# Normalised multi-threshold sign activations, five-basis binary-filter 3x3 convolution, residual add

A Trainium2 kernel in raw Bass, and a series of changes to it. Each change is traced through the code, then its result is given.

The kernel processes 32 images as 16 pairs, in a loop of three trips of four steps followed by four unrolled steps, after a prologue that fits five sign filters to the weights. For each pair Tensor transposes `x_nat` into PSUM, Scalar copies it to `x_ch`, and Vector with one gathering matmul and a Scalar square root turns it into per-channel moments and thresholds. Scalar writes three sign activations into `signs`; Vector sums their high parts and Pool their low parts into `s_even`, and sync-queue DMAs make the shifted copy `s_odd`. Tensor convolves into two PSUM banks, Scalar scales the result, Tensor transposes it back, and Vector adds `y_const` and `x_nat` into `y_nat`, which is stored in two halves. Counting semaphores such as `signed`, `x_copied`, `thr_ready` and `y_added` order everything between engines, and `vec` orders dependent Vector instructions.

## The inputs

The reference program's inputs, by name, type and shape:

~~~text
x: float32 [32, 56, 56, 32]
L0_conv_W: float32 [3, 3, 32, 32]
L0_conv_beta: float32 [3]
L0_conv_v: float32 [3]
L0_conv_bias: float32 [3]
~~~

## The kernel

This version passes the check below.

~~~python
from contextlib import ExitStack
import concourse.bass as bass
from concourse import mybir
FP32 = mybir.dt.float32
FP16 = mybir.dt.float16
ALU = mybir.AluOpType
ACT = mybir.ActivationFunctionType
AX = mybir.AxisListType
IMAGES, H, W, C = 32, 56, 56, 32
TAPS = 3
N_ACT = 3
M_FIL = 5
PAIRS = IMAGES // 2
ROWS = 2 * H
G = 4
BLOCKS = W // G
POS = BLOCKS * ROWS
HP = H + 2
BLK = 2 * HP
CHUNKS = 4
CB = [4, 4, 4, 2]
CO = [4, 4, 4, 3]
BANK = 512
UNROLL = 4
AHEAD = 3
GRID = 2.0 ** 9
LO_SCALE = 2.0 ** 10
W_SCALE = 2.0 ** 10
ROUND = 1.5 * 2.0 ** 23
GN_EPS = 1e-5
GC = C // 2
GP = GC * (M_FIL + 1)
def preact_conv_kernel(nc, x, w, beta, v, bias, out):
    ctx = ExitStack()
    with ctx:
        def sb(name, shape, dt=FP32):
            return ctx.enter_context(nc.sbuf_tensor(name, shape, dt))
        def ps(name, shape):
            return ctx.enter_context(nc.psum_tensor(name, shape, FP32))
        def sem(name):
            return ctx.enter_context(nc.semaphore(name))
        x_nat = [sb(f"x_nat{i}", [ROWS, W * C]) for i in range(UNROLL)]
        y_nat = [sb(f"y_nat{i}", [ROWS, W * C]) for i in range(2)]
        x_ch = [sb(f"x_ch{i}", [128, 2, BLOCKS, H]) for i in range(2)]
        signs = [sb(f"signs{i}", [128, N_ACT, BLOCKS, 2, H], FP16) for i in range(2)]
        part1 = sb("part1", [128, POS], FP16)
        part2 = sb("part2", [128, POS], FP16)
        part3 = sb("part3", [128, POS], FP16)
        part4 = sb("part4", [128, POS], FP16)
        half_hi = sb("half_hi", [128, POS], FP16)
        s_even = [sb(f"s_even{i}", [128, 2, BLOCKS * BLK], FP16) for i in range(2)]
        s_odd = [sb(f"s_odd{i}", [128, 2, (BLOCKS + 1) * BLK], FP16) for i in range(2)]
        y_ch = [sb(f"y_ch{i}", [128, 4 * ROWS]) for i in range(2)]
        raw_stats = [sb(f"raw_stats{i}", [128, 2, 2, 6]) for i in range(2)]
        lane_stats = [sb(f"lane_stats{i}", [128, 2, 3]) for i in range(2)]
        spread_stats = [sb(f"spread_stats{i}", [128, G, 6]) for i in range(2)]
        moments = [sb(f"moments{i}", [128, 2, 2]) for i in range(2)]
        var_eps = sb("var_eps", [128, 2])
        root = sb("root", [128, 2])
        inv_root = sb("inv_root", [128, 2])
        twice_dev = sb("twice_dev", [128, 2])
        neg_thr = [sb(f"neg_thr{i}", [128, N_ACT, 2]) for i in range(2)]
        ident = sb("ident", [128, 128])
        own_group = sb("own_group", [128, G])
        same_ch = sb("same_ch", [128, G, C])
        same_ch_row = sb("same_ch_row", [128, C])
        wait_carrier = sb("wait_carrier", [128, 2, 2])
        opening = sb("opening", [128, 8])
        ones = sb("ones", [128, 128])
        eps_col = sb("eps_col", [128, 1])
        params = sb("params", [128, 3, N_ACT])
        magn = sb("magn", [128, N_ACT])
        pick = sb("pick", [128, 2, N_ACT])
        order = sb("order", [128, 2, N_ACT])
        tmp = sb("tmp", [128, 9, N_ACT])
        ratio_hi = sb("ratio_hi", [128, 2])
        ratio_lo = sb("ratio_lo", [128, 2])
        w_raw = sb("w_raw", [128, TAPS, 2, C])
        filt = sb("filt", [128, TAPS, 2, C, M_FIL + 1])
        gram_prod = sb("gram_prod", [GP, M_FIL + 1, GC])
        w_stat = sb("w_stat", [128, 16])
        w_bias = sb("w_bias", [128, M_FIL])
        gram_lane = sb("gram_lane", [GP, M_FIL + 1])
        gram_spread = sb("gram_spread", [GP, M_FIL, M_FIL + 1])
        own_filter = sb("own_filter", [GP, M_FIL])
        same_col = sb("same_col", [GP, GC])
        gram = sb("gram", [128, M_FIL, M_FIL + 1])
        outer = sb("outer", [128, M_FIL, M_FIL + 1])
        neg_row = sb("neg_row", [128, M_FIL, M_FIL + 1])
        alpha = sb("alpha", [128, M_FIL])
        inv = sb("inv", [128, M_FIL])
        size = sb("size", [128, 3])
        w_eff = sb("w_eff", [128, TAPS, 2, C])
        w_mm = sb("w_mm", [128, 3, TAPS, 2, C], FP16)
        y_scale = sb("y_scale", [128, 1])
        y_const = sb("y_const", [128, 1])
        x_ps = [ps(f"x_ps{i}", [128, BANK]) for i in range(2)]
        conv_ps = [ps(f"conv_ps{i}", [128, BANK]) for i in range(2)]
        y_ps = [ps(f"y_ps{i}", [128, BANK]) for i in range(2)]
        stat_ps = ps("stat_ps", [128, BANK])
        w_ps = ps("w_ps", [128, BANK])
        x_loaded = [sem(f"x_loaded{i}") for i in range(UNROLL)]
        x_transposed = sem("x_transposed")
        x_copied = [sem(f"x_copied{i}") for i in range(2)]
        lanes_ready = sem("lanes_ready")
        gathered = sem("gathered")
        moments_ready = sem("moments_ready")
        root_ready = sem("root_ready")
        thr_ready = sem("thr_ready")
        signed = sem("signed")
        hi_made, lo_made = sem("hi_made"), sem("lo_made")
        shifted_hi = [sem(f"shifted_hi{i}") for i in range(2)]
        shifted_lo = [sem(f"shifted_lo{i}") for i in range(2)]
        conv_done = sem("conv_done")
        y_scaled = [sem(f"y_scaled{i}") for i in range(2)]
        y_transposed = sem("y_transposed")
        y_added = [sem(f"y_added{i}") for i in range(2)]
        y_stored = [sem(f"y_stored{i}") for i in range(2)]
        ident_zero, ident_ready = sem("ident_zero"), sem("ident_ready")
        same_ch_ready = sem("same_ch_ready")
        pads_ready = sem("pads_ready")
        ratios_ready = sem("ratios_ready")
        params_loaded = sem("params_loaded")
        bias_loaded = sem("bias_loaded")
        w_loaded = sem("w_loaded")
        consts_ready = sem("consts_ready")
        w_lane_stats = sem("w_lane_stats")
        w_summed = sem("w_summed")
        w_var_ready = sem("w_var_ready")
        w_root_ready = sem("w_root_ready")
        w_bias_ready = sem("w_bias_ready")
        w_signed = sem("w_signed")
        w_copied = sem("w_copied")
        corners_zero = sem("corners_zero")
        gram_made = sem("gram_made")
        gram_lanes = sem("gram_lanes")
        gram_summed = sem("gram_summed")
        w_ready = sem("w_ready")
        out_terms_ready = sem("out_terms_ready")
        vec = sem("vec")
        lo_parts = sem("lo_parts")
        x_pairs = x.rearrange("(n a) h w c -> n (a h) (w c)", a=2)
        out_pairs = out.rearrange("(n a) h w c -> n (a h) (w c)", a=2)
        OPEN = 1
        def place(j, k, depth):
            return k % depth, (UNROLL // depth) * j + k // depth
        def stages(k0):
            return dict(load=k0 + UNROLL < PAIRS and k0 >= 0, bring=k0 + AHEAD < PAIRS,
                        stats=0 <= k0 + 2 < PAIRS, weigh=0 <= k0 + 1 < PAIRS, conv=k0 >= 0)
        HALF = C * 31
        LOOP = 3
        FULL = dict(load=True, bring=True, stats=True, weigh=True, conv=True)
        def main_steps(eng, step):
            with eng.Fori(0, LOOP) as j:
                for k in range(UNROLL):
                    step(j, k, **FULL)
            for k in range(UNROLL):
                step(LOOP, k, **stages(UNROLL * LOOP + k))
        def load_filter(eng, o):
            eng.dma_start(w_raw[C * o:C * (o + TAPS), :, o, :], w.rearrange("a k i o -> (k i) a o"))\
                .then_inc(w_loaded, 16)
        block = ctx.enter_context(nc.Block())
        @block.sync
        def _(sp):
            load_filter(sp, 0)
            for k in range(UNROLL):
                sp.dma_start(x_nat[k][:], x_pairs[k]).then_inc(x_loaded[k], 16)
            sp.dma_start(params[:, 2, :], bias.partition_broadcast(128)).then_inc(bias_loaded, 16)
            def step(j, k, load, bring, stats, weigh, conv):
                if weigh:
                    b, uses = place(j, k + 1, 2)
                    for part, made, shifted in ((0, hi_made, shifted_hi), (1, lo_made, shifted_lo)):
                        sp.wait_ge(made, 4 * j + k + 2)
                        sp.dma_start(s_odd[b][0:64, part, BLK:], s_even[b][64:128, part, :])\
                            .then_inc(shifted[b], 16)
                        sp.dma_start(s_odd[b][64:128, part, 0:BLOCKS * BLK], s_even[b][0:64, part, :])\
                            .then_inc(shifted[b], 16)
                if conv:
                    b, uses = place(j, k, 2)
                    sp.wait_ge(y_added[1], OPEN + 2 * (4 * j + k) + 1)
                    sp.dma_start(out_pairs[4 * j + k][:, 0:HALF], y_nat[b][:, 0:HALF]).then_inc(y_stored[b], 16)
                    sp.wait_ge(y_added[1], OPEN + 2 * (4 * j + k + 1))
                    if load:
                        s, _ = place(j, k, UNROLL)
                        sp.dma_start(x_nat[s][:], x_pairs[4 * j + k + UNROLL]).then_inc(x_loaded[s], 16)
                    sp.dma_start(out_pairs[4 * j + k][:, HALF:], y_nat[b][:, HALF:]).then_inc(y_stored[b], 16)
            step(0, -1, **stages(-1))
            main_steps(sp, step)
            for b in range(2):
                sp.wait_ge(y_stored[b], 16 * (OPEN + PAIRS))
        @block.gpsimd
        def _(pool):
            for i, p in enumerate((beta, v)):
                pool.dma_start(params[:, i, :], p.partition_broadcast(128)).then_inc(params_loaded, 16)
            pool.memset(ident[:], 0.0).then_inc(ident_zero, 1)
            pool.wait_ge(ident_zero, 1)
            pool.affine_select(out=ident[:], in_=ident[:], compare_op=ALU.not_equal, fill=1.0, base=0,
                               pattern=[[-1, 128]], channel_multiplier=1).then_inc(ident_ready, 1)
            for i, (s, n) in enumerate([(conv_done, 1), (y_transposed, 1), (y_scaled[0], 1), (y_scaled[1], 1),
                                        (y_added[0], 1), (y_added[1], 1), (y_stored[0], 16), (y_stored[1], 16)]):
                pool.memset(opening[:, i:i + 1], 0.0).then_inc(s, n)
            for b in range(2):
                edge = s_even[b][:].rearrange("p s (r h) -> p (s r) h", h=HP)
                pool.memset(edge[:, :, 0], 0.0).then_inc(pads_ready, 1)
                pool.memset(edge[:, :, HP - 1], 0.0).then_inc(pads_ready, 1)
                pool.memset(s_odd[b][:, :, 0:BLK], 0.0).then_inc(pads_ready, 1)
                pool.memset(s_odd[b][:, :, BLOCKS * BLK:], 0.0).then_inc(pads_ready, 1)
            pool.wait_ge(w_loaded, 32)
            pool.tensor_copy(filt[0:96, :, 0, :, M_FIL], w_raw[0:96, :, 0, :]).then_inc(w_copied, 1)
            pool.wait_ge(w_copied, 1)
            pool.wait_ge(w_signed, M_FIL)
            pool.memset(filt[0:C, :, 1, :, 0:M_FIL], 0.0).then_inc(corners_zero, 1)
            pool.memset(filt[3 * C:4 * C, :, 0, :, 0:M_FIL], 0.0).then_inc(corners_zero, 1)
            pool.wait_ge(corners_zero, 2)
            pool.wait_ge(ratios_ready, 1)
            def step(j, k, load, bring, stats, weigh, conv):
                if not weigh:
                    return
                r = 4 * j + k + 1
                b, _ = place(j, k + 1, 2)
                if conv:
                    pool.wait_ge(lo_made, r)
                    pool.wait_ge(conv_done, OPEN + CHUNKS * (r - 1))
                else:
                    pool.wait_ge(pads_ready, 8)
                for n, part in ((1, part3), (2, part4)):
                    pool.wait_ge(signed, 6 * r + 2 * n)
                    pool.tensor_tensor(wait_carrier[:, n - 1, :], ratio_lo[:], ratio_lo[:], ALU.add)
                    pool.tensor_scalar(part[:], signs[b][:, n].rearrange("p i a h -> p (i a h)"),
                                       ratio_lo[:, n - 1:n], 1.0, ALU.mult, ALU.mult).then_inc(lo_parts, 1)
                pool.wait_ge(lo_parts, 2 * (r + 1))
                pool.tensor_tensor(s_even[b][:, 1, :].rearrange("p (r h) -> p r h", h=HP)[:, :, 1:1 + H],
                                   part3[:].rearrange("p (r h) -> p r h", h=H),
                                   part4[:].rearrange("p (r h) -> p r h", h=H), ALU.add).then_inc(lo_made, 1)
            step(0, -1, **stages(-1))
            main_steps(pool, step)
        @block.scalar
        def _(act):
            load_filter(act, 1)
            def copy_in(j, k, c):
                q = k + AHEAD
                b, _ = place(j, q, 2)
                if c == 0 and not (isinstance(j, int) and 4 * j + q < 2):
                    act.wait_ge(signed, 6 * (4 * j + q - 1))
                act.wait_ge(x_transposed, CHUNKS * (4 * j + q) + c + 1)
                n = CB[c]
                act.activation(x_ch[b][:, :, 4 * c:4 * c + n, :].rearrange("p a i h -> p i a h"),
                               x_ps[c % 2][:, 0:n * ROWS].rearrange("p (i a h) -> p i a h", a=2, h=H),
                               ACT.Copy).then_inc(x_copied[c % 2], 1)
            def sign(j, k, n, a):
                b, _ = place(j, k, 2)
                act.activation(signs[b][:, n, :, a, :], x_ch[b][:, a], ACT.Sign,
                               bias=neg_thr[b][:, n, a:a + 1]).then_inc(signed, 1)
            def take_root(j, k):
                b, _ = place(j, k + 2, 2)
                act.wait_ge(moments_ready, 2 * (4 * j + k + 3))
                act.activation(root[:], moments[b][:, :, 1], ACT.Sqrt, bias=eps_col[:]).then_inc(root_ready, 1)
            def scale_out(j, k, c):
                b = c % 2
                act.wait_ge(conv_done, OPEN + CHUNKS * (4 * j + k) + c + 1)
                act.wait_ge(y_transposed, OPEN + CHUNKS * (4 * j + k) + c - 1 if c else
                            OPEN + CHUNKS * (4 * j + k))
                n = CB[c] * ROWS
                if CO[c] > CB[c]:
                    act.activation(y_ch[b][0:C, n:n + ROWS], conv_ps[b][0:C, n:n + ROWS], ACT.Copy,
                                   scale=y_scale[0:C, :])
                act.activation(y_ch[b][:, 0:n], conv_ps[b][:, 0:n], ACT.Copy,
                               scale=y_scale[:]).then_inc(y_scaled[b], 1)
            def step(j, k, load, bring, stats, weigh, conv):
                if weigh:
                    sign(j, k + 1, 2, 1)
                    sign(j, k + 1, 0, 0)
                if conv:
                    scale_out(j, k, 0)
                if weigh:
                    sign(j, k + 1, 0, 1)
                if conv:
                    scale_out(j, k, 1)
                if stats:
                    take_root(j, k)
                if bring:
                    copy_in(j, k, 0)
                if stats:
                    act.wait_ge(thr_ready, 3 * (4 * j + k + 3))
                    if not (isinstance(j, int) and 4 * j + k < 0):
                        act.wait_ge(hi_made, 4 * j + k + 1)
                        act.wait_ge(lo_made, 4 * j + k + 1)
                    sign(j, k + 2, 1, 0)
                if conv:
                    scale_out(j, k, 2)
                if bring:
                    copy_in(j, k, 1)
                if stats:
                    sign(j, k + 2, 1, 1)
                if conv:
                    scale_out(j, k, 3)
                if bring:
                    copy_in(j, k, 2)
                    copy_in(j, k, 3)
                if stats:
                    sign(j, k + 2, 2, 0)
            act.wait_ge(w_var_ready, 1)
            act.activation(w_stat[:, 5:6], w_stat[:, 4:5], ACT.Sqrt).then_inc(w_root_ready, 1)
            for c in range(CHUNKS):
                copy_in(0, -3, c)
            act.wait_ge(w_bias_ready, M_FIL)
            for m in range(M_FIL):
                act.activation(filt[:, :, :, :, m], w_raw[:], ACT.Sign, bias=w_bias[:, m:m + 1]).then_inc(w_signed, 1)
            copy_in(0, -2, 0)
            copy_in(0, -2, 1)
            act.wait_ge(consts_ready, 1)
            take_root(0, -2)
            copy_in(0, -2, 2)
            copy_in(0, -2, 3)
            act.wait_ge(thr_ready, 3)
            for n, a in ((1, 0), (1, 1), (2, 0), (2, 1), (0, 0), (0, 1)):
                sign(0, 0, n, a)
            take_root(0, -1)
            for c in range(CHUNKS):
                copy_in(0, -1, c)
            act.wait_ge(thr_ready, 6)
            for n, a in ((1, 0), (1, 1), (2, 0)):
                sign(0, 1, n, a)
            act.wait_ge(out_terms_ready, 1)
            main_steps(act, step)
        @block.vector
        def _(dve):
            done = {"n": 0, "base": 0}
            def mark(ins):
                ins.then_inc(vec, 1)
                done["n"] += 1
            def count():
                return done["n"]
            def settle(n=None):
                dve.wait_ge(vec, done["base"] + (done["n"] if n is None else n))
            def link(ins):
                mark(ins)
                settle()
            tt, ts, stt = nc.vector.tensor_tensor, nc.vector.tensor_scalar, nc.vector.scalar_tensor_tensor
            nc.vector.memset(w_raw[0:C, :, 1, :], 0.0)
            nc.vector.memset(w_raw[3 * C:4 * C, :, 0, :], 0.0)
            for i in range(2):
                mark(nc.vector.memset(lane_stats[i][:], 1.0))
            nc.vector.memset(ones[:], 1.0)
            nc.vector.memset(eps_col[:], GN_EPS).then_inc(consts_ready, 1)
            def masks():
                dve.wait_ge(ident_ready, 1)
                mark(nc.vector.reduce_sum(own_group[:], ident[:].rearrange("p (g c) -> p g c", g=G), axis=AX.X))
                mark(nc.vector.reduce_sum(same_ch_row[:], ident[:].rearrange("p (g c) -> p c g", g=G), axis=AX.X))
                n = count()
                col = ident[0:GP, 0:GP].rearrange("p (c m) -> p m c", c=GC)
                mark(nc.vector.reduce_sum(own_filter[:], col[:, 0:M_FIL], axis=AX.X))
                mark(nc.vector.reduce_sum(same_col[:], col.rearrange("p m c -> p c m"), axis=AX.X))
                settle(n)
                nc.vector.tensor_copy(same_ch[:], same_ch_row[:].unsqueeze(1).broadcast_to([128, G, C]))\
                    .then_inc(same_ch_ready, 1)
            def filter_lanes():
                dve.wait_ge(w_loaded, 32)
                link(nc.vector.bn_stats(w_stat[0:96, 6:12], w_raw[0:96, :, 0, :]))
                link(nc.vector.bn_aggr(w_stat[0:96, 0:2], w_stat[0:96, 6:12]))
                link(tt(w_stat[0:96, 2:3], w_stat[0:96, 0:1], w_stat[0:96, 0:1], ALU.mult))
                tt(w_stat[0:96, 1:2], w_stat[0:96, 1:2], w_stat[0:96, 2:3], ALU.add).then_inc(w_lane_stats, 1)
            def filter_var():
                dve.wait_ge(w_summed, 1)
                link(ts(w_stat[:, 12:14], w_ps[:, 0:2], 1.0 / 96, None, ALU.mult))
                link(tt(w_stat[:, 3:4], w_stat[:, 12:13], w_stat[:, 12:13], ALU.mult))
                tt(w_stat[:, 4:5], w_stat[:, 13:14], w_stat[:, 3:4], ALU.subtract).then_inc(w_var_ready, 1)
            def filter_bias():
                dve.wait_ge(w_root_ready, 1)
                dve.wait_ge(w_var_ready, 1)
                link(nc.vector.reciprocal(w_stat[:, 14:15], w_stat[:, 5:6]))
                link(tt(w_stat[:, 14:15], w_stat[:, 14:15], w_stat[:, 4:5], ALU.mult))
                link(tt(w_stat[:, 15:16], w_stat[:, 14:15], w_stat[:, 5:6], ALU.add))
                for m in range(M_FIL):
                    u = -1.0 + m * 2.0 / (M_FIL - 1)
                    stt(w_bias[:, m:m + 1], w_stat[:, 15:16], 0.5 * u, w_stat[:, 12:13],
                        ALU.mult, ALU.subtract).then_inc(w_bias_ready, 1)
            def order_beta():
                link(stt(magn[:], params[:, 0, :], -1.0, params[:, 0, :], ALU.mult, ALU.max))
                mark(nc.vector.tensor_copy(tmp[:, 1, :], params[:, 0, :]))
                mark(ts(tmp[:, 2, :], params[:, 1, :], 0.5, 0.5, ALU.subtract, ALU.mult))
                mark(tt(tmp[:, 0, 1:2], magn[:, 1:2], magn[:, 2:3], ALU.is_ge))
                link(tt(tmp[:, 0, 0:1], magn[:, 1:2], magn[:, 2:3], ALU.max))
                link(tt(pick[:, 0, 0:1], magn[:, 0:1], tmp[:, 0, 0:1], ALU.is_ge))
                link(ts(pick[:, 1, 0:1], pick[:, 0, 0:1], -1.0, 1.0, ALU.mult, ALU.add))
                link(tt(pick[:, 0, 1:2], tmp[:, 0, 1:2], pick[:, 1, 0:1], ALU.mult))
                link(tt(pick[:, 0, 2:3], pick[:, 1, 0:1], pick[:, 0, 1:2], ALU.subtract))
                link(ts(pick[:, 1, 1:3], pick[:, 0, 1:3], -1.0, 1.0, ALU.mult, ALU.add))
                src = tmp[:, 1:3, :]
                mark(tt(tmp[:, 3:5, :], src, pick[:, 0:1, :].broadcast_to([128, 2, N_ACT]), ALU.mult))
                mark(tt(tmp[:, 5:7, 0:2], src[:, :, 1:3], pick[:, 1:2, 1:3].broadcast_to([128, 2, 2]), ALU.mult))
                link(tt(tmp[:, 7:9, 0:2], src[:, :, 0:1].broadcast_to([128, 2, 2]),
                        pick[:, 0:1, 1:3].broadcast_to([128, 2, 2]), ALU.mult))
                mark(nc.vector.reduce_sum(order[:, :, 0], tmp[:, 3:5, :], axis=AX.X))
                link(tt(order[:, :, 1:3], tmp[:, 5:7, 0:2], tmp[:, 7:9, 0:2], ALU.add))
            def split_ratios():
                link(ts(tmp[:, 5, 0:1], order[:, 0, 0:1], 0.0, None, ALU.is_equal))
                link(tt(tmp[:, 5, 1:2], tmp[:, 5, 0:1], order[:, 0, 0:1], ALU.add))
                link(nc.vector.reciprocal(tmp[:, 5, 2:3], tmp[:, 5, 1:2]))
                link(ts(tmp[:, 6, 0:2], order[:, 0, 1:3], tmp[:, 5, 2:3], None, ALU.mult))
                link(ts(tmp[:, 7, 0:2], tmp[:, 6, 0:2], GRID, ROUND, ALU.mult, ALU.add))
                link(ts(ratio_hi[:], tmp[:, 7, 0:2], ROUND, 1.0 / GRID, ALU.subtract, ALU.mult))
                link(tt(tmp[:, 3, 0:2], tmp[:, 6, 0:2], ratio_hi[:], ALU.subtract))
                ts(ratio_lo[:], tmp[:, 3, 0:2], LO_SCALE, None, ALU.mult).then_inc(ratios_ready, 1)
            def filter_gram():
                dve.wait_ge(gram_made, 1)
                link(tt(gram_prod[:], w_ps[0:GP, 0:GP].rearrange("p (c m) -> p m c", c=GC),
                        same_col[:].unsqueeze(1).broadcast_to([GP, M_FIL + 1, GC]), ALU.mult))
                link(nc.vector.reduce_sum(gram_lane[:], gram_prod[:], axis=AX.X))
                tt(gram_spread[:], own_filter[:].unsqueeze(2).broadcast_to([GP, M_FIL, M_FIL + 1]),
                   gram_lane[:].unsqueeze(1).broadcast_to([GP, M_FIL, M_FIL + 1]), ALU.mult).then_inc(gram_lanes, 1)
            def eliminate(m):
                g = gram[:]
                r = M_FIL - 1 - m
                mark(nc.vector.reciprocal(inv[:, m:m + 1], g[:, m, m:m + 1]))
                if r:
                    link(tt(outer[:, m + 1:, m + 1:], g[:, m, m + 1:M_FIL].unsqueeze(2).broadcast_to([128, r, r + 1]),
                            g[:, m, m + 1:].unsqueeze(1).broadcast_to([128, r, r + 1]), ALU.mult))
                    mark(stt(gram[:, m + 1:, m + 1:], outer[:, m + 1:, m + 1:], inv[:, m:m + 1],
                             g[:, m + 1:, m + 1:], ALU.mult, ALU.subtract))
                    n = count()
                    mark(ts(neg_row[:, m, m + 1:], g[:, m, m + 1:], inv[:, m:m + 1], -1.0, ALU.mult, ALU.mult))
                else:
                    n = count()
                    settle()
                mark(ts(alpha[:, m:m + 1], g[:, m, M_FIL:], inv[:, m:m + 1], None, ALU.mult))
                settle(n)
            def substitute():
                settle()
                for m in range(M_FIL - 1, 0, -1):
                    link(stt(alpha[:, 0:m], neg_row[:, 0:m, m], alpha[:, m:m + 1], alpha[:, 0:m], ALU.mult, ALU.add))
            def filter_parts():
                flat_w = w_eff[:].rearrange("p a o c -> p (a o c)")
                fl = [filt[:, :, :, :, m].rearrange("p a o c -> p (a o c)") for m in range(M_FIL)]
                dve.wait_ge(corners_zero, 2)
                mark(stt(w_stat[:, 6:11], alpha[:], -1.0, alpha[:], ALU.mult, ALU.max))
                link(ts(flat_w, fl[0], alpha[:, 0:1], None, ALU.mult))
                mark(nc.vector.reduce_sum(size[:, 0:1], w_stat[:, 6:11], axis=AX.X))
                link(stt(flat_w, fl[1], alpha[:, 1:2], flat_w, ALU.mult, ALU.add))
                mark(nc.vector.reciprocal(size[:, 1:2], size[:, 0:1]))
                link(stt(flat_w, fl[2], alpha[:, 2:3], flat_w, ALU.mult, ALU.add))
                mark(ts(size[:, 2:3], size[:, 1:2], W_SCALE, None, ALU.mult))
                link(stt(flat_w, fl[3], alpha[:, 3:4], flat_w, ALU.mult, ALU.add))
                mark(ts(y_scale[:], size[:, 0:1], order[:, 0, 0:1], 1.0 / W_SCALE, ALU.mult, ALU.mult))
                link(stt(flat_w, fl[4], alpha[:, 4:5], flat_w, ALU.mult, ALU.add))
                wm = [w_mm[:, i].rearrange("p a o c -> p (a o c)") for i in range(3)]
                link(ts(wm[0], flat_w, size[:, 2:3], None, ALU.mult))
                stt(wm[1], flat_w, size[:, 2:3], wm[0], ALU.mult, ALU.subtract).then_inc(w_ready, 1)
                ts(wm[2], wm[0], 1.0 / LO_SCALE, None, ALU.mult).then_inc(w_ready, 1)
            def out_const():
                mark(nc.vector.reduce_sum(w_stat[:, 0:1], alpha[:], axis=AX.X))
                dve.wait_ge(bias_loaded, 16)
                link(tt(tmp[:, 0, :], params[:, 0, :], params[:, 2, :], ALU.mult))
                link(nc.vector.reduce_sum(w_stat[:, 1:2], tmp[:, 0, :], axis=AX.X))
                tt(y_const[:], w_stat[:, 0:1], w_stat[:, 1:2], ALU.mult).then_inc(out_terms_ready, 1)
                dve.wait_ge(out_terms_ready, 1)
            def flat(b, n):
                return signs[b][:, n].rearrange("p i a h -> p (i a h)")
            def rows(t):
                return t.rearrange("p (r h) -> p r h", h=H)
            def add_x(j, k, c):
                b, _ = place(j, k, 2)
                s, _ = place(j, k, UNROLL)
                dve.wait_ge(y_transposed, OPEN + CHUNKS * (4 * j + k) + c + 1)
                lo, hi = max(16 * c - 1, 0), min(16 * c + 15, W)
                off = C if c == 0 else 0
                stt(y_nat[b][:, C * lo:C * hi], y_ps[c % 2][0:ROWS, off:off + C * (hi - lo)],
                    y_const[0:ROWS, :], x_nat[s][:, C * lo:C * hi],
                    ALU.add, ALU.add).then_inc(y_added[c % 2], 1)
            def lane_moments(j, k, half):
                b, _ = place(j, k, 2)
                for i in range(2):
                    dve.wait_ge(x_copied[i], 2 * (4 * j + k) + half + 1)
                for a in range(2):
                    mark(nc.vector.bn_stats(raw_stats[b][:, a, half, :],
                                            x_ch[b][:, a, 7 * half:7 * half + 7, :].rearrange("p i h -> p (i h)")))
            def spread_lanes(j, k):
                b, _ = place(j, k, 2)
                for a in range(2):
                    mark(nc.vector.bn_aggr(lane_stats[b][:, a, 1:3],
                                           raw_stats[b][:, a].rearrange("p i s -> p (i s)")))
                settle()
                tt(spread_stats[b][:], own_group[:].unsqueeze(2).broadcast_to([128, G, 6]),
                   lane_stats[b][:].rearrange("p a s -> p (a s)").unsqueeze(1).broadcast_to([128, G, 6]),
                   ALU.mult).then_inc(lanes_ready, 1)
            def pair_moments(j, k):
                q = 4 * j + k
                b, _ = place(j, k, 2)
                st = stat_ps[:, 0:G * 6].rearrange("p (g a s) -> p g a s", g=G, a=2)
                for a in range(2):
                    nc.vector.bn_aggr(moments[b][:, a, :], st[:, :, a, :]).then_inc(moments_ready, 1)
                dve.wait_ge(moments_ready, 2 * (q + 1))
                mark(ts(var_eps[:], moments[b][:, :, 1], GN_EPS, None, ALU.add))
            def thresholds(j, k):
                q = 4 * j + k
                b, _ = place(j, k, 2)
                dve.wait_ge(root_ready, q + 1)
                link(nc.vector.reciprocal(inv_root[:], root[:]))
                link(tt(twice_dev[:], var_eps[:], inv_root[:], ALU.mult))
                link(tt(twice_dev[:], twice_dev[:], root[:], ALU.add))
                for n in range(N_ACT):
                    stt(neg_thr[b][:, n, :], twice_dev[:], order[:, 1, n:n + 1], moments[b][:, :, 0],
                        ALU.mult, ALU.subtract).then_inc(thr_ready, 1)
            def weigh_sign(j, k, n, part):
                b, _ = place(j, k, 2)
                dve.wait_ge(signed, 6 * (4 * j + k) + 2 * n)
                mark(ts(part[:], flat(b, n), ratio_hi[:, n - 1:n], None, ALU.mult))
            def sum_high(j, k, before=True):
                r = 4 * j + k
                b, _ = place(j, k, 2)
                dve.wait_ge(signed, 6 * (r + 1))
                if before:
                    dve.wait_ge(conv_done, OPEN + CHUNKS * (r - 1))
                else:
                    dve.wait_ge(pads_ready, 8)
                tt(s_even[b][:, 0, :].rearrange("p (r h) -> p r h", h=HP)[:, :, 1:1 + H], rows(half_hi[:]),
                   signs[b][:, 0].rearrange("p i a h -> p (i a) h"), ALU.add).then_inc(hi_made, 1)
            def step(j, k, load, bring, stats, weigh, conv):
                if stats:
                    lane_moments(j, k + 2, 1)
                    settle()
                if weigh:
                    weigh_sign(j, k + 1, 1, part1)
                if stats:
                    spread_lanes(j, k + 2)
                if weigh:
                    dve.wait_ge(signed, 6 * (4 * j + k + 1) + 4)
                if stats:
                    dve.wait_ge(gathered, 4 * j + k + 3)
                if weigh:
                    weigh_sign(j, k + 1, 2, part2)
                if stats:
                    pair_moments(j, k + 2)
                if weigh:
                    settle()
                    link(tt(half_hi[:], part1[:], part2[:], ALU.add))
                    sum_high(j, k + 1)
                if stats:
                    thresholds(j, k + 2)
                dve.wait_ge(y_stored[k % 2], 16 * (OPEN + 4 * j + 2 * (k // 2)))
                add_x(j, k, 0)
                add_x(j, k, 1)
                if bring:
                    lane_moments(j, k + AHEAD, 0)
                add_x(j, k, 2)
                add_x(j, k, 3)
            filter_lanes()
            masks()
            filter_var()
            filter_bias()
            dve.wait_ge(params_loaded, 32)
            order_beta()
            lane_moments(0, 0, 0)
            lane_moments(0, 0, 1)
            settle()
            spread_lanes(0, 0)
            split_ratios()
            dve.wait_ge(gathered, 1)
            pair_moments(0, 0)
            thresholds(0, 0)
            filter_gram()
            lane_moments(0, 1, 0)
            dve.wait_ge(gram_summed, 1)
            link(nc.vector.tensor_copy(gram[:], w_ps[:, 128:128 + 30].rearrange("p (m n) -> p m n", m=M_FIL)))
            eliminate(0)
            eliminate(1)
            lane_moments(0, 1, 1)
            eliminate(2)
            weigh_sign(0, 0, 1, part1)
            spread_lanes(0, 1)
            eliminate(3)
            eliminate(4)
            substitute()
            weigh_sign(0, 0, 2, part2)
            dve.wait_ge(gathered, 2)
            pair_moments(0, 1)
            link(tt(half_hi[:], part1[:], part2[:], ALU.add))
            sum_high(0, 0, before=False)
            thresholds(0, 1)
            filter_parts()
            out_const()
            lane_moments(0, 2, 0)
            start = done["n"]
            with dve.Fori(0, LOOP) as j:
                done["base"] = UNROLL * MARKS_PER_STEP * j
                for k in range(UNROLL):
                    step(j, k, **FULL)
                assert done["n"] - start == UNROLL * MARKS_PER_STEP, (done["n"] - start) / UNROLL
            done["base"], done["n"] = 0, start + UNROLL * MARKS_PER_STEP * LOOP
            for k in range(UNROLL):
                step(LOOP, k, **stages(UNROLL * LOOP + k))
        @block.tensor
        def _(pe):
            def bring_in(j, k, c):
                q = k + AHEAD
                s, uses = place(j, q, UNROLL)
                if c == 0:
                    pe.wait_ge(x_loaded[s], 16 * (uses + 1))
                if not (isinstance(j, int) and 4 * j + q == 0 and c < 2):
                    pe.wait_ge(x_copied[c % 2], 2 * (4 * j + q) + c // 2)
                for i in range(CB[c]):
                    blk = 4 * c + i
                    last = nc.tensor.transpose(x_ps[c % 2][:, i * ROWS:(i + 1) * ROWS],
                                               x_nat[s][:, 128 * blk:128 * (blk + 1)], ident[0:ROWS, 0:ROWS])
                last.then_inc(x_transposed, 1)
            def gather_lanes(j, k):
                q = 4 * j + k + 2
                b, _ = place(j, k + 2, 2)
                pe.wait_ge(lanes_ready, q + 1)
                if not (isinstance(j, int) and q == 0):
                    pe.wait_ge(moments_ready, 2 * q)
                nc.tensor.matmul(stat_ps[:, 0:6 * G], same_ch[:].rearrange("p g c -> p (g c)"),
                                 spread_stats[b][:].rearrange("p g s -> p (g s)"),
                                 start=True, stop=True).then_inc(gathered, 1)
            PRODUCTS = [(0, 0), (0, 1), (1, 2)]
            def convolve(j, k, c, stats=False):
                b, uses = place(j, k, 2)
                bank = c % 2
                pe.wait_ge(y_scaled[bank], OPEN + 2 * (4 * j + k) + c // 2)
                even = s_even[b][:].rearrange("p s (r h) -> p s r h", h=HP)
                odd = s_odd[b][:].rearrange("p s (r h) -> p s r h", h=HP)
                for n, (part, kind) in enumerate(PRODUCTS):
                    if n == 1 and stats:
                        gather_lanes(j, k)
                    if c == 0 and n in (0, 2):
                        made, shifted = ((hi_made, shifted_hi), (lo_made, shifted_lo))[part]
                        pe.wait_ge(made, 4 * j + k + 1)
                        pe.wait_ge(shifted[b], 32 * (uses + 1))
                    for t in range(TAPS):
                        first, end = n == 0 and t == 0, n == 2 and t == TAPS - 1
                        wt = w_mm[:, kind, t].rearrange("p o c -> p (o c)")
                        r0 = 2 * 4 * c
                        nc.tensor.matmul(conv_ps[bank][0:64, 0:CO[c] * ROWS], wt,
                                         odd[:, part, r0:r0 + 2 * CO[c], t:t + H], start=first, stop=end)
                        last = nc.tensor.matmul(conv_ps[bank][64:128, 0:CB[c] * ROWS], wt,
                                                even[:, part, r0:r0 + 2 * CB[c], t:t + H], start=first, stop=end)
                last.then_inc(conv_done, 1)
            def bring_out(j, k, c):
                bank = c % 2
                pe.wait_ge(y_scaled[bank], OPEN + 2 * (4 * j + k) + c // 2 + 1)
                pe.wait_ge(y_added[bank], OPEN + 2 * (4 * j + k) + c // 2)
                for i in range(CO[c]):
                    p = 128 if i < CB[c] else C
                    last = nc.tensor.transpose(y_ps[bank][0:ROWS, 128 * i:128 * i + p],
                                               y_ch[bank][0:p, i * ROWS:(i + 1) * ROWS], ident[0:p, 0:p])
                last.then_inc(y_transposed, 1)
            def step(j, k, load, bring, stats, weigh, conv):
                if conv:
                    convolve(j, k, 0)
                    convolve(j, k, 1, stats)
                if bring:
                    bring_in(j, k, 0)
                if conv:
                    bring_out(j, k, 0)
                    convolve(j, k, 2)
                if bring:
                    bring_in(j, k, 1)
                if conv:
                    bring_out(j, k, 1)
                    convolve(j, k, 3)
                if bring:
                    bring_in(j, k, 2)
                if conv:
                    bring_out(j, k, 2)
                if bring:
                    bring_in(j, k, 3)
                if conv:
                    bring_out(j, k, 3)
            pe.wait_ge(w_lane_stats, 1)
            pe.wait_ge(consts_ready, 1)
            nc.tensor.matmul(w_ps[:, 0:2], ones[0:96, :], w_stat[0:96, 0:2], start=True, stop=True)\
                .then_inc(w_summed, 1)
            pe.wait_ge(ident_ready, 1)
            for c in range(CHUNKS):
                bring_in(0, -3, c)
            bring_in(0, -2, 0)
            bring_in(0, -2, 1)
            pe.wait_ge(same_ch_ready, 1)
            gather_lanes(0, -2)
            pe.wait_ge(w_signed, M_FIL)
            pe.wait_ge(w_copied, 1)
            for a in range(TAPS):
                for h in range(C // GC):
                    col = slice(GC * h, GC * (h + 1))
                    fc = filt[0:96, a, 0, col, :].rearrange("p c m -> p (c m)")
                    last = nc.tensor.matmul(w_ps[0:GP, 0:GP], fc, fc, start=a + h == 0,
                                            stop=(a + 1) * (h + 1) == TAPS * (C // GC))
            last.then_inc(gram_made, 1)
            bring_in(0, -2, 2)
            bring_in(0, -2, 3)
            pe.wait_ge(gram_lanes, 1)
            nc.tensor.matmul(w_ps[:, 128:128 + 30], ones[0:GP, :], gram_spread[:].rearrange("p m n -> p (m n)"),
                             start=True, stop=True).then_inc(gram_summed, 1)
            bring_in(0, -1, 0)
            bring_in(0, -1, 1)
            gather_lanes(0, -1)
            bring_in(0, -1, 2)
            bring_in(0, -1, 3)
            pe.wait_ge(w_ready, 2)
            main_steps(pe, step)
MARKS_PER_STEP = 13
_INS = ["x", "L0_conv_W", "L0_conv_beta", "L0_conv_v", "L0_conv_bias"]
def kernel(**inputs):
    import numpy as np
    import concourse.bacc as bacc
    from concourse.bass_utils import run_bass_kernel_spmd
    nc = bacc.Bacc("TRN2", target_bir_lowering=False, num_devices=1)
    arrays, args = {}, []
    for name in _INS:
        a = np.ascontiguousarray(inputs[name])
        arrays[f"in_{name}"] = a
        args.append(nc.dram_tensor(f"in_{name}", a.shape, mybir.dt.from_np(a.dtype), kind="ExternalInput").ap())
    out = nc.dram_tensor("out_0", inputs["x"].shape, FP32, kind="ExternalOutput").ap()
    preact_conv_kernel(nc, *args, out)
    r = run_bass_kernel_spmd(nc, [arrays], core_ids=[0])
    return r.results[0]["out_0"]
~~~

## The check

Each version is built for the chip and then run in the instruction-level simulator with its race detector on. The run must end, and the outputs must be finite and agree with the reference within bounds. A version can fail by a data race (a PSUM bank conflict among them), a semaphore race, a deadlock, NaN or inf, wrong values, a read of memory that it has not written, or a refusal by the build. The simulator fills memory that was never written with NaN and refuses most reads of bytes that still belong to an earlier tile.

## Change 1, to the kernel above

~~~diff
--- before.py
+++ after.py
@@ -410,7 +410,7 @@
                 tt(gram_spread[:], own_filter[:].unsqueeze(2).broadcast_to([GP, M_FIL, M_FIL + 1]),
                    gram_lane[:].unsqueeze(1).broadcast_to([GP, M_FIL, M_FIL + 1]), ALU.mult).then_inc(gram_lanes, 1)
             def eliminate(m):
-                g = gram[:]
+                g = w_ps[:, 128:128 + 30].rearrange("p (m n) -> p m n", m=M_FIL) if m == 0 else gram[:]
                 r = M_FIL - 1 - m
                 mark(nc.vector.reciprocal(inv[:, m:m + 1], g[:, m, m:m + 1]))
                 if r:
@@ -431,7 +431,7 @@
                     link(stt(alpha[:, 0:m], neg_row[:, 0:m, m], alpha[:, m:m + 1], alpha[:, 0:m], ALU.mult, ALU.add))
             def filter_parts():
                 flat_w = w_eff[:].rearrange("p a o c -> p (a o c)")
-                fl = [filt[:, :, :, :, m].rearrange("p a o c -> p (a o c)") for m in range(M_FIL)]
+                fl = [filt[:, m].rearrange("p a o c -> p (a o c)") for m in range(M_FIL)]
                 dve.wait_ge(corners_zero, 2)
                 mark(stt(w_stat[:, 6:11], alpha[:], -1.0, alpha[:], ALU.mult, ALU.max))
                 link(ts(flat_w, fl[0], alpha[:, 0:1], None, ALU.mult))
~~~

The change makes `eliminate(0)` read the Gram matrix from `w_ps` instead of `gram`, and builds each `fl[m]` in `filter_parts` from `filt[:, m]`. Two things are to be checked: whether every Vector instruction in `eliminate(0)` takes operands from memories the engine can read together, and whether each `fl[m]` is an in-range view of sign filter `m` with the shape of `flat_w`.

In `eliminate(0)` the name `g` is now a view of `w_ps`, a PSUM tensor, and `r` is 4. The `reciprocal` takes one tensor from PSUM. The next instruction, `link(tt(outer[:, m + 1:, m + 1:], ...`, multiplies `g[:, m, m + 1:M_FIL]` by `g[:, m, m + 1:]`; both are broadcast tensor inputs and both lie in `w_ps`. The Trainium skill's page "PSUM — Partial Sum Buffer" allows a VectorE instruction one tensor input from PSUM, and says that the second of two is read as zeros. The build refuses this `tensor_tensor`.

The views in `filter_parts` hold a second fault. `filt` has shape `[128, TAPS, 2, C, M_FIL + 1]`, so `filt[:, m]` indexes the tap axis of size 3 with `m` up to 4. Where it is in range it flattens to 2 × 32 × 6 = 384 columns, against 3 × 2 × 32 = 192 in `flat_w`. The Vector block calls `eliminate(0)` before `filter_parts()`, so the PSUM operands are met first.

Verdict: the build refuses it.

Result: the version was refused by the build.

~~~text
AssertionError: tensor_tensor: in0 and in1 cannot both be in PSUM; an instruction reads at most one non-scalar input from PSUM (copy one to SBUF first)
  line 714, in kernel: preact_conv_kernel(nc, *args, out)
  line 326, in preact_conv_kernel: @block.vector
  line 565, in _: eliminate(0)
  line 417, in eliminate: link(tt(outer[:, m + 1:, m + 1:], g[:, m, m + 1:M_FIL].unsqueeze(2).broadcast_to([128, r, r + 1]),
~~~

## Change 2, to the kernel above

~~~diff
--- before.py
+++ after.py
@@ -99,7 +99,7 @@
         y_ps = [ps(f"y_ps{i}", [128, BANK]) for i in range(2)]
         stat_ps = ps("stat_ps", [128, BANK])
         w_ps = ps("w_ps", [128, BANK])
-        x_loaded = [sem(f"x_loaded{i}") for i in range(UNROLL)]
+        x_loaded = [[sem(f"x_{half}_loaded{i}") for i in range(UNROLL)] for half in ("left", "right")]
         x_transposed = sem("x_transposed")
         x_copied = [sem(f"x_copied{i}") for i in range(2)]
         lanes_ready = sem("lanes_ready")
@@ -148,6 +148,7 @@
             return dict(load=k0 + UNROLL < PAIRS and k0 >= 0, bring=k0 + AHEAD < PAIRS,
                         stats=0 <= k0 + 2 < PAIRS, weigh=0 <= k0 + 1 < PAIRS, conv=k0 >= 0)
         HALF = C * 31
+        HALVES = [slice(0, HALF), slice(HALF, W * C)]
         LOOP = 3
         FULL = dict(load=True, bring=True, stats=True, weigh=True, conv=True)
         def main_steps(eng, step):
@@ -162,9 +163,17 @@
         block = ctx.enter_context(nc.Block())
         @block.sync
         def _(sp):
+            def load_x(j, k, half):
+                s, _ = place(j, k, UNROLL)
+                sp.dma_start(x_nat[s][:, HALVES[half]], x_pairs[4 * j + k][:, HALVES[half]])\
+                    .then_inc(x_loaded[half][s], 16)
             load_filter(sp, 0)
-            for k in range(UNROLL):
-                sp.dma_start(x_nat[k][:], x_pairs[k]).then_inc(x_loaded[k], 16)
+            load_x(0, 0, 0)
+            load_x(0, 0, 1)
+            sp.dma_start(params[:, 1, :], v.partition_broadcast(128)).then_inc(params_loaded, 16)
+            for k in range(1, UNROLL):
+                load_x(0, k, 0)
+                load_x(0, k, 1)
             sp.dma_start(params[:, 2, :], bias.partition_broadcast(128)).then_inc(bias_loaded, 16)
             def step(j, k, load, bring, stats, weigh, conv):
                 if weigh:
@@ -177,21 +186,17 @@
                             .then_inc(shifted[b], 16)
                 if conv:
                     b, uses = place(j, k, 2)
-                    sp.wait_ge(y_added[1], OPEN + 2 * (4 * j + k) + 1)
-                    sp.dma_start(out_pairs[4 * j + k][:, 0:HALF], y_nat[b][:, 0:HALF]).then_inc(y_stored[b], 16)
-                    sp.wait_ge(y_added[1], OPEN + 2 * (4 * j + k + 1))
-                    if load:
-                        s, _ = place(j, k, UNROLL)
-                        sp.dma_start(x_nat[s][:], x_pairs[4 * j + k + UNROLL]).then_inc(x_loaded[s], 16)
-                    sp.dma_start(out_pairs[4 * j + k][:, HALF:], y_nat[b][:, HALF:]).then_inc(y_stored[b], 16)
+                    for half, cols in enumerate(HALVES):
+                        sp.wait_ge(y_added[1], OPEN + 2 * (4 * j + k) + half + 1)
+                        if load:
+                            load_x(j, k + UNROLL, half)
+                        sp.dma_start(out_pairs[4 * j + k][:, cols], y_nat[b][:, cols]).then_inc(y_stored[b], 16)
             step(0, -1, **stages(-1))
             main_steps(sp, step)
             for b in range(2):
                 sp.wait_ge(y_stored[b], 16 * (OPEN + PAIRS))
         @block.gpsimd
         def _(pool):
-            for i, p in enumerate((beta, v)):
-                pool.dma_start(params[:, i, :], p.partition_broadcast(128)).then_inc(params_loaded, 16)
             pool.memset(ident[:], 0.0).then_inc(ident_zero, 1)
             pool.wait_ge(ident_zero, 1)
             pool.affine_select(out=ident[:], in_=ident[:], compare_op=ALU.not_equal, fill=1.0, base=0,
@@ -237,6 +242,7 @@
         @block.scalar
         def _(act):
             load_filter(act, 1)
+            act.dma_start(params[:, 0, :], beta.partition_broadcast(128)).then_inc(params_loaded, 16)
             def copy_in(j, k, c):
                 q = k + AHEAD
                 b, _ = place(j, q, 2)
@@ -310,14 +316,16 @@
             copy_in(0, -2, 1)
             act.wait_ge(consts_ready, 1)
             take_root(0, -2)
+            act.wait_ge(thr_ready, 3)
+            sign(0, 0, 1, 0)
             copy_in(0, -2, 2)
+            sign(0, 0, 1, 1)
             copy_in(0, -2, 3)
-            act.wait_ge(thr_ready, 3)
-            for n, a in ((1, 0), (1, 1), (2, 0), (2, 1), (0, 0), (0, 1)):
+            for n, a in ((2, 0), (2, 1), (0, 0), (0, 1)):
                 sign(0, 0, n, a)
-            take_root(0, -1)
             for c in range(CHUNKS):
                 copy_in(0, -1, c)
+            take_root(0, -1)
             act.wait_ge(thr_ready, 6)
             for n, a in ((1, 0), (1, 1), (2, 0)):
                 sign(0, 1, n, a)
@@ -564,21 +572,23 @@
             link(nc.vector.tensor_copy(gram[:], w_ps[:, 128:128 + 30].rearrange("p (m n) -> p m n", m=M_FIL)))
             eliminate(0)
             eliminate(1)
-            lane_moments(0, 1, 1)
+            weigh_sign(0, 0, 1, part1)
             eliminate(2)
-            weigh_sign(0, 0, 1, part1)
-            spread_lanes(0, 1)
             eliminate(3)
             eliminate(4)
             substitute()
             weigh_sign(0, 0, 2, part2)
+            settle()
+            link(tt(half_hi[:], part1[:], part2[:], ALU.add))
+            sum_high(0, 0, before=False)
+            filter_parts()
+            lane_moments(0, 1, 1)
+            settle()
+            spread_lanes(0, 1)
+            out_const()
             dve.wait_ge(gathered, 2)
             pair_moments(0, 1)
-            link(tt(half_hi[:], part1[:], part2[:], ALU.add))
-            sum_high(0, 0, before=False)
             thresholds(0, 1)
-            filter_parts()
-            out_const()
             lane_moments(0, 2, 0)
             start = done["n"]
             with dve.Fori(0, LOOP) as j:
@@ -594,8 +604,8 @@
             def bring_in(j, k, c):
                 q = k + AHEAD
                 s, uses = place(j, q, UNROLL)
-                if c == 0:
-                    pe.wait_ge(x_loaded[s], 16 * (uses + 1))
+                if c < 2:
+                    pe.wait_ge(x_loaded[c][s], 16 * (uses + 1))
                 if not (isinstance(j, int) and 4 * j + q == 0 and c < 2):
                     pe.wait_ge(x_copied[c % 2], 2 * (4 * j + q) + c // 2)
                 for i in range(CB[c]):
@@ -693,9 +703,9 @@
                              start=True, stop=True).then_inc(gram_summed, 1)
             bring_in(0, -1, 0)
             bring_in(0, -1, 1)
-            gather_lanes(0, -1)
             bring_in(0, -1, 2)
             bring_in(0, -1, 3)
+            gather_lanes(0, -1)
             pe.wait_ge(w_ready, 2)
             main_steps(pe, step)
 MARKS_PER_STEP = 13
~~~

The change splits `x_nat` loads into halves with separate semaphores, moves the `beta` and `v` loads to other queues, and reorders the prologue on three engines. Two things are to be checked: whether `bring_in` waits for every `x_nat` column it reads and `load_x` overwrites only columns `add_x` has finished with, and whether the reordered prologue waits on `signed`, `gathered` and `thr_ready` can all be met.

`HALF` is 992. Chunk 0 of `bring_in` reads columns 0–511, chunk 1 reads 512–1023, and chunks 2 and 3 the rest. Tensor waits for the left half at c = 0 and the right at c = 1, so chunk 1's straddle is covered. `add_x` chunks 0 and 1 read columns 0–991, chunks 2 and 3 read 992–1791. `y_added[1]` counts chunks 1 and 3, and the Trainium skill's page "PSUM — Partial Sum Buffer" calls the Vector queue strict FIFO. Tensor's transposes of a pair precede the `bring_out` that `add_x` waits for. Each `load_x` thus follows the readers of its half. `params_loaded` still totals 32, from two DMAs to different rows.

In the prologue, `thr_ready` 3 needs pair 0's copies, `gathered` 1 and `root_ready` 1, none of which needs a Scalar instruction after Scalar's wait. Scalar then brings `signed` to 6 and both `x_copied` to 4, which serves `sum_high(0, 0, before=False)`, `lane_moments(0, 1, 1)` and `lanes_ready` 2. Tensor finishes pair 2's chunks on the loads and Scalar's copies, then gives `gathered` 2. `moments_ready` 4, `root_ready` 2 and `thr_ready` 6 follow, so every wait is met.

Verdict: it passes the check.

Result: the version passed the check.

## Change 3, to the kernel above

~~~diff
--- before.py
+++ after.py
@@ -310,14 +310,16 @@
             copy_in(0, -2, 1)
             act.wait_ge(consts_ready, 1)
             take_root(0, -2)
+            act.wait_ge(thr_ready, 3)
+            sign(0, 0, 1, 0)
             copy_in(0, -2, 2)
+            sign(0, 0, 1, 1)
             copy_in(0, -2, 3)
-            act.wait_ge(thr_ready, 3)
-            for n, a in ((1, 0), (1, 1), (2, 0), (2, 1), (0, 0), (0, 1)):
+            for n, a in ((2, 0), (2, 1), (0, 0), (0, 1)):
                 sign(0, 0, n, a)
-            take_root(0, -1)
             for c in range(CHUNKS):
                 copy_in(0, -1, c)
+            take_root(0, -1)
             act.wait_ge(thr_ready, 6)
             for n, a in ((1, 0), (1, 1), (2, 0)):
                 sign(0, 1, n, a)
~~~

The change reorders the Scalar prologue, interleaving first-pair `sign` calls with `copy_in(0, -2, 2)` and `copy_in(0, -2, 3)` and placing `take_root(0, -1)` after the `copy_in(0, -1, c)` loop. Two things are to be checked: whether `thr_ready` can reach 3 before `copy_in(0, -2, 2)` runs, and whether Tensor and Vector can supply all four `copy_in(0, -1, c)` chunks before `root_ready` reaches 2.

Vector raises `thr_ready` to 3 in `thresholds(0, 0)`. Before it come `lane_moments(0, 0, 1)`, which needs both `x_copied` at 2 from pair 0, then `gathered` 1 and `root_ready` 1. Tensor issues `gather_lanes(0, -2)` after `bring_in(0, -2, 1)`, which also needs only pair 0's copies, and `take_root(0, -2)` precedes Scalar's wait. Nothing there needs `copy_in(0, -2, 2)`, so the moved wait is met.

After that, Scalar brings both `x_copied` to 4 and `signed` to 6 before `copy_in(0, -1, 0)`. That copy overwrites `x_ch[0]`, whose six signs are done. Tensor runs `bring_in` 0 and 1 of pair 2 on `x_copied` 4, then `gather_lanes(0, -1)` waits for `lanes_ready` 2. Vector gives it in `spread_lanes(0, 1)`, after waits for `x_copied` 4 and `signed` 2. Chunks 2 and 3 follow, needing `x_copied` 5, and `x_transposed` reaches 12. Vector first waits for `root_ready` 2 in `thresholds(0, 1)`, after `pair_moments(0, 1)` has set `moments_ready` to 4, which is what `take_root(0, -1)` awaits. No circle forms.

Verdict: it passes the check.

Result: the version passed the check.
